# A change to a kernel

A Trainium2 kernel in raw Bass. Each change is traced through the code before it is run; then its result is given, and at the end why.

## The inputs

The reference program's inputs, by name, type and shape:

~~~text
L0_attn_x: float32 [4, 1024, 256]
L0_attn_Wq: float32 [256, 256]
L0_attn_bq: float32 [256]
L0_attn_Wk: float32 [256, 64]
L0_attn_bk: float32 [64]
L0_attn_Wv: float32 [256, 64]
L0_attn_bv: float32 [64]
L0_attn_Wc: float32 [64, 64]
L0_attn_We: float32 [64, 64]
L0_attn_Wo: float32 [256, 256]
L0_attn_bo: float32 [256]
L0_attn_gamma: float32 [256]
L0_attn_beta: float32 [256]
L0_ffn_W_r: float32 [256, 256]
L0_ffn_W_k: float32 [256, 256]
L0_ffn_W_v: float32 [256, 256]
L0_ffn_mu_r: float32 [256]
L0_ffn_mu_k: float32 [256]
~~~

## The kernel

This version passes the check below. Parts that the changes do not touch are left out, as marked.

~~~python
from contextlib import ExitStack
import numpy as np
import concourse.bass as bass
from concourse import mybir
P = 128
ALU = mybir.AluOpType
ACT = mybir.ActivationFunctionType
F32 = mybir.dt.float32
F32R = mybir.dt.float32r
AX_X = mybir.AxisListType.X
LN_EPS = 1e-5
DEN_EPS = 1e-6
def build(nc, x, wq, bq, wk, bk, wv, bv, wc, we, wo, bo, gamma, beta, w_r, w_k, w_v, mu_r, mu_k, out):
    NB, S, D = x.shape
    NC = S // P
    KD = D // P
    G, HD = 4, 16
    KV = G * HD
    HALF = P // 2
    T = NB * P
# ... lines 21 to 23 left out
    with ExitStack() as ctx:
        def sb(name, *shape):
            return ctx.enter_context(nc.sbuf_tensor(name, [P, *shape], F32))
        def parts(name, *shape):
            return [ctx.enter_context(nc.sbuf_tensor(f"{name}_{part}", [P, *shape], F32R)) for part in ("high", "low")]
        def sem(name):
            return ctx.enter_context(nc.semaphore(name))
# ... lines 31 to 35 left out
        ps_w = [bank("ps_w0"), bank("ps_w1")]
        ident = sb("ident", P)
        tri = sb("tri", P)
        causal = sb("causal", HALF)
        head_ones = sb("head_ones", 32)
# ... lines 41 to 46 stand in the diff
        bkv_col = sb("bkv_col", 2)
        wo_sb = sb("wo_sb", 2, D)
        bq_col, neg_bq, bq_1 = sb("bq_col", 2), sb("neg_bq", 2), sb("bq_1", 2)
# ... lines 50 to 53 left out
        x_in = [sb(f"x_in{i}", NB, D) for i in range(2)]
        a_tok = sb("a_tok", NB, D)
        abo_tok = [sb(f"abo_tok{i}", NB, D) for i in range(2)]
        xb_tok = [sb(f"xb_tok{i}", NB, D) for i in range(2)]
        stats0, mv0, rstd0 = sb("stats0", NB, 6), sb("mv0", NB, 2), sb("rstd0", NB)
        aT = sb("aT", KD, T)
        qf = [sb(f"qf{i}", 2, T) for i in range(2)]
# ... lines 61 to 66 left out
        ksum, ksum_carry = sb("ksum", T), sb("ksum_carry", NB)
        prod = sb("prod", 2, T)
        denT, den, rden, rdenT, rden_bc = sb("denT", T), sb("den", NB, 16), sb("rden", NB, 16), ctx.enter_context(nc.sbuf_tensor("rdenT", [P, T], F32R)), sb("rden_bc", 2, T)
        rden_parts = sb("rden_parts", NB, 2, 16)
        dstate = sb("dstate", NB, 2, P)
        state = [sb(f"state{i}", NB, 2, P) for i in range(2)]
        probs = sb("probs", 2, 2, 512)
        y_tok, t_tok, z_tok = sb("y_tok", NB, D), sb("t_tok", NB, D), sb("z_tok", NB, D)
        x2_tok = [sb(f"x2_tok{i}", NB, D) for i in range(2)]
        stats1, mv1, rstd1 = sb("stats1", NB, 6), sb("mv1", NB, 2), sb("rstd1", NB)
        stats2, mv2, rstd2, nbias2 = sb("stats2", NB, 6), sb("mv2", NB, 2), sb("rstd2", NB), sb("nbias2", NB)
        zT = sb("zT", KD, NB, P + 1)
# ... lines 79 to 91 stand in the diff
        wq_in = view(tanh_r, KD * D, KD, D)
        wkvT, bkv_lhs = view(rden_bc, 0, 2, D), view(rden_bc, 2 * D, 2, P)
        wk_in, wv_in = view(rden_bc, 2 * D + 2 * P, KD, KV), view(rden_bc, 2 * D + 2 * P + KD * KV, KD, KV)
        spread = view(y_tok, 0, 2, P)
        wq_p, wo_p = parts("wq", KD, 2, P), parts("wo", 2, D)
        wr_p, wk_p, wv_p = parts("wrT", KD, D), parts("wkT", KD, D), parts("wvT", KD, D)
        aT_p, oT_p = parts("aT", KD, T), parts("oT", 2, NB, 2, HALF)
        xr_p, xk_p, ka_p = parts("xr", KD, NB, P), parts("xk", KD, NB, P), parts("k_act", 2, T)
        kv_in, q_in, ffn_w_in, rows_in = sem("kv_weights_in"), sem("q_weights_in"), sem("ffn_weights_in"), sem("rows_in")
        wq_ready, out_stored = sem("wq_ready"), sem("out_stored")
        x_loaded = [sem("x_loaded0"), sem("x_loaded1")]
        pool_const, dve_const, prep_ps, prep_sb = sem("pool_const"), sem("dve_const"), sem("prep_ps"), sem("prep_sb")
        pool_link, bias_lhs = sem("pool_link"), sem("bias_lhs")
        s_st0, s_rs0, s_a, s_xb, s_ab = sem("stats0_done"), sem("rstd0_done"), sem("a_ready"), sem("xbeta_ready"), sem("abo_ready")
        s_aT_ps, s_aT = sem("aT_ps"), sem("aT_ready")
        s_q_ps, s_nq, s_eq, s_qf = sem("q_ps"), sem("negq"), sem("expq"), sem("qf_ready")
        s_kv_ps, s_kv, s_ek, s_ekm, s_kf = sem("kv_ps"), sem("kv_ready"), sem("expk"), sem("expk_min"), sem("kf_ready")
        s_kT_ps, s_kT, s_ks_ps, s_ks, s_carry = sem("kT_ps"), sem("kT_ready"), sem("ksum_ps"), sem("ksum_ready"), sem("carry_ready")
        s_dS_ps, s_dS, s_mid, s_next = sem("dstate_ps"), sem("dstate_ready"), sem("state_mid"), sem("state_next")
        s_prod, s_den_ps, s_denT, s_dtok_ps, s_den, s_rden = (
            sem("prod_ready"), sem("den_ps"), sem("denT_ready"), sem("dtok_ps"), sem("den_ready"), sem("rden_ready"))
        s_rparts = sem("rden_high_ready")
# ... lines 114 to 119 stand in the diff
        s_y_ps, s_y, s_st1, s_rs1, s_t, s_x2 = (
            sem("y_ps"), sem("y_ready"), sem("stats1_done"), sem("rstd1_done"), sem("t_ready"), sem("x2_ready"))
        s_st2, s_rs2, s_nb, s_z = sem("stats2_done"), sem("rstd2_done"), sem("nbias2_ready"), sem("z_ready")
        s_zT_ps, s_zcar, s_zT, s_dz, s_xk, s_xr = (
            sem("zT_ps"), sem("zshift_ready"), sem("zT_ready"), sem("dz_ready"), sem("xk_ready"), sem("xr_ready"))
        s_k_ps, s_rl, s_ka, s_r_ps, s_th, s_v_ps, s_gt, s_out = (
            sem("k_ps"), sem("relu_ready"), sem("kact_ready"), sem("r_ps"), sem("tanh_ready"), sem("v_ps"),
            sem("gated_ready"), sem("out_ready"))
        first = lambda c: isinstance(c, int) and c == 0
        within = lambda c: not isinstance(c, int) or c < NC
# ... lines 130 to 152 left out
        def _(sp):
            sp.sem_inc(out_stored, 16)
            def load(n, p):
                sp.dma_start(x_in[p][:], chunk_at(x, n * P * D)).then_inc(x_loaded[p], 16)
            def load_ahead(c, p):
                sp.wait_ge(s_xb, c + 1)
                sp.wait_ge(s_a, 4 * c + 4)
# ... lines 160 to 164 left out
            with nc.allow_non_contiguous_dma(reason="bias and mixing vectors, one element a partition"):
                for dst, src in kv_loads:
                    sp.dma_start(dst, src).then_inc(kv_in, 16)
                load(1, 1)
                for dst, src in ffn_loads:
                    sp.dma_start(dst, src).then_inc(ffn_w_in, 16)
                for dst, src in row_loads:
                    sp.dma_start(dst, src).then_inc(rows_in, 16)
# ... lines 173 to 186 left out
        def _(pool):
            links = [0]
            def link(ins):
                links[0] += 1
                ins.then_inc(pool_link, 1)
                pool.wait_ge(pool_link, links[0])
            def rstd(dst, mv, eps, stats_done, stats_value, done, value):
                pool.wait_ge(stats_done, stats_value)
# ... lines 195 to 202 stand in the diff
                nc.gpsimd.tensor_tensor(xb_tok[p][:], x_in[p][:], beta_bc[:].unsqueeze(1).to_broadcast([P, NB, D]),
                                        ALU.add).then_inc(s_xb, 1)
# ... lines 205 to 207 left out
            def split_o(c):
                pool.wait_ge(s_oTh, c + 1)
                for a in range(2):
                    nc.gpsimd.tensor_tensor(oT_p[1][:, a], oT[:, a], oT_p[0][:, a].bitcast(F32), ALU.subtract).then_inc(s_oTl, 1)
            def add_bo(c, p):
                pool.wait_ge(s_a, 4 * c + 4)
                if not isinstance(c, int) or c >= 2:
# ... lines 215 to 223 stand in the diff
                    pool.wait_ge(s_gt, 2 * m + i + 2)
# ... lines 225 to 254 stand in the diff
            link(nc.gpsimd.affine_select(out=ident[:], in_=ident[:], compare_op=ALU.not_equal, fill=1.0, base=0,
                                         pattern=[[-1, P]], channel_multiplier=1))
            link(nc.gpsimd.memset(head_ones[:], 1.0))
            link(nc.gpsimd.affine_select(out=head_ones[:], in_=head_ones[:], compare_op=ALU.is_ge, fill=0.0, base=0,
                                         pattern=[[-16, 32]], channel_multiplier=1))
# ... lines 260 to 265 stand in the diff
                nc.gpsimd.memset(t[:], 0.0)
            norm_x(0)
            link(nc.gpsimd.memset(tri[:], 1.0))
            link(nc.gpsimd.affine_select(out=tri[:], in_=tri[:], compare_op=ALU.is_ge, fill=0.0, base=0,
                                         pattern=[[1, P]], channel_multiplier=-1))
            link(nc.gpsimd.memset(causal[:], 1.0))
            for u in range(2):
                half = causal[HALF * u:HALF * u + HALF, :]
                link(nc.gpsimd.affine_select(out=half, in_=half, compare_op=ALU.is_ge, fill=0.0, base=0,
                                             pattern=[[1, HALF]], channel_multiplier=-1))
            link(nc.gpsimd.memset(head_rep[:], 1.0))
# ... lines 277 to 283 left out
            for part in range(2):
                last = nc.gpsimd.affine_select(out=spr, in_=spr, compare_op=ALU.not_equal, fill=1.0, base=-16 * part,
                                               pattern=[[-8, 2], [-1, 8], [0, HD]], channel_multiplier=1)
                if part == 0:
                    link(last)
# ... lines 289 to 292 left out
            pool.wait_ge(rows_in, ROWS_IN)
            add_bo(0, 0)
# ... lines 295 to 301 stand in the diff
            mm, tr = nc.tensor.matmul, nc.tensor.transpose
            def product(out, lhs, rhs, first_k, last_k):
# ... lines 304 to 306 left out
            def transpose_a(n):
                pe.wait_ge(s_a, 4 * n + 4)
                if not first(n):
                    pe.wait_ge(s_ks, 4 * n)
                for k in range(KD):
                    for b in range(NB):
                        last = tr(ps_x[k][:, b * P:(b + 1) * P], a_tok[:, b, k * P:(k + 1) * P], ident[:])
                    last.then_inc(s_aT_ps, 1)
            def queries(n, a):
                if a == 0:
                    pe.wait_ge(s_aTl, n + 1)
                for k in range(KD):
                    last = product(ps_x[a][:, :], [w[:, k, a, :] for w in wq_p], [t[:, k, :] for t in aT_p],
                                   k == 0, k == KD - 1)
                last.then_inc(s_q_ps, 1)
# ... lines 322 to 327 left out
            def out_projection(m, i, banks):
                if i == 0:
                    pe.wait_ge(s_oTl, 2 * m + 2)
                if banks is ps_w:
                    pe.wait_ge(s_gt, 2 * m + 1)
                for b in (2 * i, 2 * i + 1):
                    for a in range(2):
                        last = product(banks[i][:, (b % 2) * D:(b % 2 + 1) * D], [t[:, a, b, :, :] for t in oT_p],
                                       [w[:, a, :] for w in wo_p], a == 0, a == 1)
                last.then_inc(s_y_ps, 1)
# ... lines 338 to 356 left out
            def scores(c, p, b):
                if b == 0:
                    pe.wait_ge(s_kT, 2 * c + 2)
                    pe.wait_ge(s_dS, c + 1)
                    if not first(c):
                        pe.wait_ge(s_oT, 2 * c)
                else:
                    pe.wait_ge(s_pr, 8 * c + 2 * b)
                for pair in range(2):
                    if pair:
                        if b == 0:
                            pe.wait_ge(s_mid, c + 1)
                        from_state(c, p, b, 0)
                        pe.wait_ge(s_sc, 16 * c + 4 * b + 2)
                    for g in (2 * pair, 2 * pair + 1):
                        for j in range(2):
                            for u in range(2):
                                rows, t0 = slice(32 * g, 32 * g + 32), b * P + HALF * u
                                col = (pair * 2 + j) * P
                                last = mm(ps_z[g % 2][HALF * u:HALF * u + HALF, col:col + P], kfT[rows, j, t0:t0 + HALF],
                                          qf[p][rows, :, t0:t0 + HALF], start=True, stop=True, skip_group_check=True)
                        last.then_inc(s_sc, 1)
# ... lines 379 to 382 left out
            def outputs(c, p, b):
# ... lines 384 to 388 left out
                for j in range(2):
                    for u in range(2):
                        rows = slice(HALF * u, HALF * u + HALF)
                        for g in range(G):
                            col = (g // 2 * 2 + j) * P
                            last = mm(ps_y[u][32 * g:32 * g + 32, cols], v_pad[p][rows, j, b, g, :, :],
                                      probs[rows, b % 2, g % 2, col:col + P], start=False, stop=(j == 1),
                                      skip_group_check=True)
                last.then_inc(s_o, 1)
            def denominators(c):
                pe.wait_ge(s_prod, c + 1)
                if not first(c):
                    pe.wait_ge(s_y, 2 * c)
# ... lines 402 to 415 stand in the diff
                last.then_inc(s_rT_ps, 1)
            def spread_reciprocals(c):
# ... lines 418 to 422 left out
            def transpose_z(m, c):
                pe.wait_ge(s_z, 4 * m + 4)
# ... lines 425 to 431 stand in the diff
                    last.then_inc(s_zT_ps, 1)
            def mix_k(m, c):
# ... lines 434 to 436 left out
                for n in range(2):
                    for k in range(KD):
                        last = product(ps_w[n][:, :], [w[:, k, n * P:(n + 1) * P] for w in wk_p],
                                       [t[:, k, :, :] for t in xk_p], k == 0, k == KD - 1)
                    last.then_inc(s_k_ps, 1)
            def mix_r(m, c):
# ... lines 443 to 447 left out
                else:
                    pe.wait_ge(s_ks, 4 * c + 8)
# ... lines 450 to 455 left out
            def mix_v(m):
                pe.wait_ge(s_kal, 2 * m + 2)
                for b in range(NB):
                    for k in range(KD):
                        last = product(ps_w[b // 2][:, (b % 2) * D:(b % 2 + 1) * D],
# ... lines 461 to 463 left out
                        last.then_inc(s_v_ps, 1)
            def step(c, p, mix):
# ... lines 466 to 489 stand in the diff
                key_sums(c + 1)
                if mix:
                    mix_k(c - 1, c)
                    mix_r(c - 1, c)
                    mix_v(c - 1)
# ... lines 495 to 511 stand in the diff
                pe.wait_ge(s_pr, 8 * c + 8)
                out_projection(c, 0, ps_z)
                out_projection(c, 1, ps_z)
# ... lines 515 to 554 left out
            pe.wait_ge(s_qf, 2)
# ... lines 556 to 561 left out
        def _(act):
            def copy(dst, src, **kw):
                return nc.scalar.activation(dst, src, ACT.Copy, **kw)
            def a_out(n):
                for k in range(KD):
                    act.wait_ge(s_aT_ps, 2 * n + k + 1)
                    copy(aT[:, k, :], ps_x[k][:, :]).then_inc(s_aT, 1)
# ... lines 569 to 579 stand in the diff
            def keys(n):
                act.wait_ge(s_kv, 5 * n + 1)
                nc.scalar.activation(ek[:], kb[:], ACT.Exp).then_inc(s_ek, 1)
            def key_sums(n):
                act.wait_ge(s_kT_ps, n + 1)
                for j in range(2):
                    copy(kfT[:, j, :], ps_x[0][:, :], scale=row_mask[:, j:j + 1]).then_inc(s_kT, 1)
                act.wait_ge(s_ks_ps, n + 1)
                if not first(n):
                    act.wait_ge(s_carry, n)
                for b in range(NB):
                    nc.scalar.activation(ksum[:, b * P:(b + 1) * P], ps_x[1][:, b * P:(b + 1) * P], ACT.Identity,
                                         bias=ksum_carry[:, b:b + 1]).then_inc(s_ks, 1)
                act.wait_ge(s_ks, 4 * n + 4)
                copy(ksum_carry[:], ksum[:].rearrange("p (b t) -> p b t", b=NB)[:, :, P - 1]).then_inc(s_carry, 1)
            def denominators(c):
                act.wait_ge(s_den_ps, c + 1)
                copy(denT[0:64, :], ps_w[0][0:64, :]).then_inc(s_denT, 1)
            def reciprocals(c):
                act.wait_ge(s_rT_ps, c + 1)
                copy(rdenT[0:32, :], ps_w[0][0:32, :]).then_inc(s_rT, 1)
# ... lines 601 to 604 left out
            def split_o(c):
                act.wait_ge(s_oT, 2 * c + 2)
                copy(oT_p[0][:], oT[:]).then_inc(s_oTh, 1)
            def split_x(m, x, high, ready, done):
# ... lines 609 to 641 stand in the diff
                split_x(c, *for_k)
                split_x(c, *for_r)
# ... lines 644 to 650 stand in the diff
            def shift_z(m):
                copy(zT[:, :, :, 0], zT[:, :, :, P]).then_inc(s_zcar, 1)
                act.wait_ge(s_zcar, m + 1)
                if not first(m):
                    act.wait_ge(s_xr, 2 * m)
                for k in range(KD):
                    act.wait_ge(s_zT_ps, 2 * m + k + 1)
                    copy(zT[:, k, :, 1:P + 1], ps_w[k][:, :].rearrange("p (b t) -> p b t", b=NB)).then_inc(s_zT, 1)
            def channel(m):
                for n in range(2):
                    act.wait_ge(s_k_ps, 2 * m + n + 1)
                    nc.scalar.activation(relu_k[:, n, :], ps_w[n][:, :], ACT.Relu).then_inc(s_rl, 1)
                    act.wait_ge(s_rl, 2 * m + n + 1)
                    nc.scalar.activation(ka_p[0][:, n, :], relu_k[:, n, :], ACT.Square).then_inc(s_kah, 1)
                act.wait_ge(s_out, 2 * m + 1)
                for i in range(2):
                    act.wait_ge(s_r_ps, 2 * m + i + 1)
                    nc.scalar.activation(tanh_r[:, i, :], ps_x[i][:, :], ACT.Tanh, scale=0.5).then_inc(s_th, 1)
            with nc.allow_non_contiguous_dma(reason="bias and mixing vectors, one element a partition"):
                for dst, src in q_loads:
                    act.dma_start(dst, src).then_inc(q_in, 16)
# ... lines 672 to 682 left out
                last = copy(wq_p[0][:, k, :, :].rearrange("p a (g m) -> p a g m", g=G),
                            wq_in[:, k, :].rearrange("p (g a m) -> p a g m", g=G, a=2))
# ... lines 685 to 691 stand in the diff
            copy(wv_p[0][:].rearrange("p k n -> p (k n)"), ps_y[1][:, :], scale=0.5).then_inc(prep_sb, 1)
            act.wait_ge(rows_in, ROWS_IN)
# ... lines 694 to 698 left out
        def _(dve):
# ... lines 700 to 703 left out
            def row_stats(src, stats, mv, done, c):
                for b in range(NB):
                    V.bn_stats(stats[:, b, :], src[:, b, :]).then_inc(done, 1)
                dve.wait_ge(done, 8 * c + NB)
                V.memset(wait_carrier[:], 0.0)
                for b in range(NB):
                    V.bn_aggr(mv[:, b, :], stats[:, b, :]).then_inc(done, 1)
            def norm_x(c, p):
                dve.wait_ge(x_loaded[p], 8 * c + (16 if p == 0 else 8))
                row_stats(x_in[p], stats0, mv0, s_st0, c)
            def norm_x_scale(c, p):
                dve.wait_ge(s_st0, 8 * c + 8)
                dve.wait_ge(s_rs0, 2 * c + 2)
                if not first(c):
                    dve.wait_ge(s_aT_ps, 2 * c)
                    dve.wait_ge(s_ab, c)
                for b in range(NB):
                    V.tensor_scalar(a_tok[:, b, :], x_in[p][:, b, :], mv0[:, b, 0:1], rstd0[:, b:b + 1], ALU.subtract,
                                    ALU.mult).then_inc(s_a, 1)
            def keys_values(n, p, bank):
                dve.wait_ge(s_kv_ps, n + 1)
                kv = bank[:, :].rearrange("p (b n) -> p b n", b=NB)
                bias = bkv_bc[:].unsqueeze(1).to_broadcast([P, NB, 2 * KV])
                V.tensor_tensor(kb[:], kv[:, :, 0:KV], bias[:, :, 0:KV], ALU.add).then_inc(s_kv, 1)
                V.tensor_tensor(v_tok[:], kv[:, :, KV:2 * KV], bias[:, :, KV:2 * KV], ALU.add).then_inc(s_kv, 1)
                dve.wait_ge(s_kv, 5 * n + 2)
                V.tensor_copy(v_half[:, :, 1, :], v_tok[:])
                V.tensor_copy(v_half[0:HALF, :, 0, :], v_tok[0:HALF]).then_inc(s_kv, 1)
# ... lines 732 to 734 left out
                for j in range(2):
                    V.scalar_tensor_tensor(out=kf[:, :, j, :], in0=kb[:].rearrange("p b (g d) -> p (b g) d", d=HD),
                                           scalar=1.0, in1=ek[:].rearrange("p b (g d) -> p (b g) d", d=HD),
                                           op0=ALU.add, op1=ALU.max).then_inc(s_kf, 1)
# ... lines 739 to 741 left out
            def queries(n, p):
                for a in range(2):
                    dve.wait_ge(s_eq, 2 * n + a + 1)
                    V.scalar_tensor_tensor(out=qf[p][:, a, :], in0=ps_x[a][:, :], scalar=bq_1[:, a:a + 1],
                                           in1=eq[:, a, :], op0=ALU.add, op1=ALU.max).then_inc(s_qf, 1)
            def add_residual(m, p, i, banks):
                if i == 0:
                    dve.wait_ge(s_ab, m + 1)
                dve.wait_ge(s_y_ps, 2 * m + i + 1)
                V.tensor_tensor(y_tok[:, 2 * i:2 * i + 2, :], banks[i][:, :].rearrange("p (b d) -> p b d", b=2),
                                abo_tok[p][:, 2 * i:2 * i + 2, :], ALU.add).then_inc(s_y, 1)
                if i == 1:
                    dve.wait_ge(s_y, 2 * m + 2)
                    row_stats(y_tok, stats1, mv1, s_st1, m)
            def state_increment(c):
                dve.wait_ge(s_dS_ps, c + 1)
                if not first(c):
                    dve.wait_ge(s_next, c)
                V.tensor_tensor(dstate[:].rearrange("p b u (g j d) -> p (b u g) j d", g=G, j=2),
# ... lines 761 to 773 stand in the diff
                                    ps_z[z][:, :].rearrange("p (r s) -> p r s", s=HALF),
                                    causal[:].unsqueeze(1).to_broadcast([P, 8, HALF]), ALU.mult).then_inc(s_pr, 1)
            def second_residual(m, p):
                dve.wait_ge(s_st1, 8 * m + 8)
                for b in range(NB):
                    V.scalar_tensor_tensor(out=t_tok[:, b, :], in0=y_tok[:, b, :], scalar=mv1[:, b, 0:1], in1=gamma_bc[:],
                                           op0=ALU.subtract, op1=ALU.mult).then_inc(s_t, 1)
                dve.wait_ge(s_rs1, 2 * m + 2)
                dve.wait_ge(s_xb, m + 1)
                if not first(m):
                    dve.wait_ge(s_out, 2 * m - 1)
                for b in range(NB):
                    dve.wait_ge(s_t, 4 * m + b + 1)
                    V.scalar_tensor_tensor(out=x2_tok[p][:, b, :], in0=t_tok[:, b, :], scalar=rstd1[:, b:b + 1],
                                           in1=xb_tok[p][:, b, :], op0=ALU.mult, op1=ALU.add).then_inc(s_x2, 1)
# ... lines 789 to 799 stand in the diff
                                ps_w[1][:, :].rearrange("p (b a n) -> p b a n", b=NB, a=4)[:, :, 0:2, 0:8],
                                DEN_EPS, None, ALU.add).then_inc(s_den, 1)
                dve.wait_ge(s_den, c + 1)
                V.reciprocal(rden[:], den[:]).then_inc(s_rparts, 1)
                dve.wait_ge(s_rparts, 2 * c + 1)
# ... lines 805 to 813 stand in the diff
                    V.tensor_tensor(oT[:, :, :, u, :], ps_y[u][:, :].rearrange("p (b a s) -> p a b s", b=NB, a=2),
                                    rden_bc[:].rearrange("p a (b u s) -> p a b u s", b=NB, u=2)[:, :, :, u, :],
                                    ALU.mult).then_inc(s_oT, 1)
            def token_difference(m):
                dve.wait_ge(s_zT, 2 * m + 2)
                now, before = zT[:, :, :, 1:P + 1], zT[:, :, :, 0:P]
                V.tensor_tensor(dz[:], now.rearrange("p k b t -> p (k b) t"), before.rearrange("p k b t -> p (k b) t"),
                                ALU.subtract).then_inc(s_dz, 1)
            def token_shift(m, dst, mu, done):
                dve.wait_ge(s_dz, m + 1)
                for k in range(KD):
                    V.scalar_tensor_tensor(out=dst[:, k], in0=dz[:, k * NB:(k + 1) * NB, :], scalar=mu[:, k:k + 1],
                                           in1=zT[:, k, :, 0:P], op0=ALU.mult, op1=ALU.add).then_inc(done, 1)
            def split_x(m, x, x_p, high_done, done):
                dve.wait_ge(high_done, m + 1)
                for k in range(KD):
                    V.tensor_tensor(x_p[1][:, k], x[:, k], x_p[0][:, k].bitcast(F32), ALU.subtract).then_inc(done, 1)
            for_k, for_r = (xk, mu_k_col, s_xk), (xr, mu_r_col, s_xr)
            low_k, low_r = (xk, xk_p, s_xkh, s_xkl), (xr, xr_p, s_xrh, s_xrl)
            def square_k(m):
                for i in range(2):
                    dve.wait_ge(s_rl, 2 * m + i + 1)
                    if not first(m) or i:
                        dve.wait_ge(s_kal, 2 * m + i)
                    V.tensor_tensor(k_act[:], relu_k[:, i], relu_k[:, i], ALU.mult).then_inc(s_ka, 1)
                    dve.wait_ge(s_ka, 2 * m + i + 1)
                    dve.wait_ge(s_kah, 2 * m + i + 1)
                    V.tensor_tensor(ka_p[1][:, i], k_act[:], ka_p[0][:, i].bitcast(F32), ALU.subtract).then_inc(s_kal, 1)
            def gate(m):
                dve.wait_ge(s_out, 2 * m + 1)
                for i in range(2):
                    dve.wait_ge(s_th, 2 * m + i + 1)
                    dve.wait_ge(s_v_ps, 2 * m + i + 1)
# ... lines 847 to 900 stand in the diff
                split_x(c - 1, *low_r)
                square_k(c - 1)
                add_residual(c, p, 0, ps_z)
                add_residual(c, p, 1, ps_z)
# ... lines 905 to 911 stand in the diff
                split_x(c, *low_k)
                split_x(c, *low_r)
                square_k(c)
                gate(c)
            norm_x(0, 0)
            dve.wait_ge(pool_const, 1)
            for j in range(2):
                V.tensor_reduce(row_mask[:, j:j + 1], head_ones[:, j:8:2], AX_X, ALU.add)
            dve.wait_ge(q_in, Q_IN)
            V.tensor_scalar(neg_bq[:], bq_col[:], -1.0, None, ALU.mult)
            V.tensor_scalar(bq_1[:], bq_col[:], 1.0, None, ALU.add).then_inc(dve_const, 1)
# ... lines 923 to 936 left out
            keys_values(0, 0, ps_w[0])
            queries(0, 0)
            dve.wait_ge(pool_const, 2)
            V.tensor_copy(spread_r[0:32], spread[0:32]).then_inc(dve_const, 1)
            norm_x_scale(1, 1)
            dve.wait_ge(prep_sb, 4)
            for w, b in ((wr_p, ps_w[1]), (wk_p, ps_y[0])):
                V.tensor_tensor(w[1][:].rearrange("p k n -> p (k n)"), b[:, :],
                                w[0][:].bitcast(F32).rearrange("p k n -> p (k n)"), ALU.subtract).then_inc(weights_low, 1)
            V.scalar_tensor_tensor(out=wv_p[1][:].rearrange("p k n -> p (k n)"), in0=ps_y[1][:, :], scalar=0.5,
                                   in1=wv_p[0][:].bitcast(F32).rearrange("p k n -> p (k n)"), op0=ALU.mult,
# ... lines 948 to 953 stand in the diff
        'L0_ffn_W_v', 'L0_ffn_mu_r', 'L0_ffn_mu_k']
def kernel(**inputs):
# ... lines 956 to 961 left out
    for name in _INS:
        a = _np.ascontiguousarray(inputs[name])
        arrays[f"in_{name}_dram"] = a
        args.append(nc.dram_tensor(f"in_{name}_dram", a.shape, _mybir.dt.from_np(a.dtype), kind="ExternalInput").ap())
# ... lines 966 to 969 left out
~~~

## The check

Each version is built for the chip and then run in the instruction-level simulator with its race detector on. The run must end, and the outputs must be finite and agree with the reference within bounds. A version can fail by a data race, a semaphore race, a deadlock, NaN or inf, wrong values, a read of memory that it has not written, or a refusal by the build. The simulator fills memory that was never written with NaN and refuses most reads of bytes that still belong to an earlier tile. The race detector takes semaphore waits and drains, with what follows from them, as order. Queue order serves between TensorE's matmuls and transposes, except in the row-tile case below; on another engine it does not order a compute instruction's write after an earlier compute instruction's read, whatever the distance. It also counts as data races, when nothing orders them, two engines on one PSUM bank and 32-partition quadrant, reads included; two matmuls from different row tiles of one tiling mode into one bank and quadrant; and two Pool instructions in which different Q7 cores both read or both write the same 16 partitions, the cores being counted from each operand's start partition. A wait on an engine's compute instruction covers its earlier compute instructions. Most reads of SBUF or PSUM bytes last written under another tensor's name are refused, padding included.

## Change 1, to the kernel above

~~~diff
--- before.py
+++ after.py
@@ -41,6 +41,7 @@
         head_rep = sb("head_rep", 2 * NB, P)
         spread_r = ctx.enter_context(nc.sbuf_tensor("spread_r", [P, 2, P], F32R))
         row_mask = sb("row_mask", 2)
+        neg_one, nbias0, neg_mean0, neg_mean2 = sb("neg_one", NB), sb("nbias0", NB), sb("neg_mean0", NB), sb("neg_mean2", NB)
         neg_half, ln_eps = sb("neg_half", NB), sb("ln_eps", NB)
         ones64, wait_carrier = sb("ones64", P), sb("wait_carrier", 1)
         wc_in, we_in = sb("wc_in", 64), sb("we_in", 64)
@@ -79,13 +80,14 @@
         relu_k, k_act = sb("relu_k", 2, T), sb("k_act", T)
         tanh_r, out_tok = sb("tanh_r", 2, 512), sb("out_tok", NB, D)
         def flat(t):
-            return t[:] if len(t.shape) == 2 else t[:].rearrange("p a b -> p (a b)")
+            names = "abcd"[:len(t.shape) - 1]
+            return t[:] if len(names) == 1 else t[:].rearrange(f"p {' '.join(names)} -> p ({' '.join(names)})")
         def view(t, start, *shape):
             part = flat(t)[:, start:start + int(np.prod(shape))]
             names = "abcd"[:len(shape)]
             return part.rearrange(f"p ({' '.join(names)}) -> p {' '.join(names)}", **dict(zip(names, shape)))
         eq = view(prod, 0, 2, T)
-        oT = view(t_tok, 0, 2, NB, 2, HALF)
+        oT = view(probs, 2 * 512, 2, NB, 2, HALF)
         dz, xk, xr = view(t_tok, 0, KD * NB, P), view(y_tok, 0, KD, NB, P), view(z_tok, 0, KD, NB, P)
         gated = tanh_r
         ffn_in = [view(relu_k, 0, KD, D), view(relu_k, KD * D, KD, D), view(tanh_r, 0, KD, D)]
@@ -114,6 +116,7 @@
         s_aTh, s_aTl, s_oTh, s_oTl = sem("aT_high"), sem("aT_low"), sem("oT_high"), sem("oT_low")
         s_xkh, s_xkl, s_xrh, s_xrl, s_kah, s_kal = (
             sem("xk_high"), sem("xk_low"), sem("xr_high"), sem("xr_low"), sem("kact_high"), sem("kact_low"))
+        s_nb0 = sem("nbias0_ready")
         wo_high, weights_low = sem("wo_high"), sem("weights_low")
         s_rT_ps, s_rT, s_rb_ps, s_rb = sem("rdenT_ps"), sem("rdenT_ready"), sem("rdenbc_ps"), sem("rdenbc_ready")
         s_sc, s_pr, s_o, s_oT = sem("scores_ps"), sem("probs_ready"), sem("o_ps"), sem("oT_ready")
@@ -195,8 +198,17 @@
                 nc.gpsimd.tensor_tensor(dst[:], mv[:, :, 1], eps[:], ALU.add).then_inc(done, 1)
                 pool.wait_ge(done, value)
                 nc.gpsimd.tensor_tensor(dst[:], dst[:], neg_half[:], ALU.pow).then_inc(done, 1)
+            def negative_mean(dst, mv, rstd_, nbias, half, rstd_done, rstd_value, done, value):
+                if half == 0:
+                    nc.gpsimd.tensor_tensor(dst[:], mv[:, :, 0], neg_one[:], ALU.mult).then_inc(done, 1)
+                else:
+                    pool.wait_ge(rstd_done, rstd_value)
+                    pool.wait_ge(done, value)
+                    nc.gpsimd.tensor_tensor(nbias[:], dst[:], rstd_[:], ALU.mult).then_inc(done, 1)
             def norm_x(n):
                 rstd(rstd0, mv0, ln_eps, s_st0, 8 * n + 8, s_rs0, 2 * n + 1)
+                for half in range(2):
+                    negative_mean(neg_mean0, mv0, rstd0, nbias0, half, s_rs0, 2 * n + 2, s_nb0, 2 * n + 1)
             def add_beta(n, p):
                 if not isinstance(n, int) or n >= 2:
                     pool.wait_ge(s_x2, 4 * n - 4)
@@ -215,9 +227,17 @@
                     pool.wait_ge(s_y, 2 * c - 2)
                 nc.gpsimd.tensor_tensor(abo_tok[p][:], a_tok[:], bo_bc[:].unsqueeze(1).to_broadcast([P, NB, D]),
                                         ALU.add).then_inc(s_ab, 1)
-            def mix_norms(m):
+            def first_norm(m):
                 rstd(rstd1, mv1, ln_eps, s_st1, 8 * m + 8, s_rs1, 2 * m + 1)
+            def second_norm(m):
                 rstd(rstd2, mv2, ln_eps, s_st2, 8 * m + 8, s_rs2, 2 * m + 1)
+                for half in range(2):
+                    negative_mean(neg_mean2, mv2, rstd2, nbias2, half, s_rs2, 2 * m + 2, s_nb, 2 * m + 1)
+            def denominator_terms(c, p):
+                pool.wait_ge(s_ks, 4 * c + 4)
+                pool.wait_ge(s_qf, 2 * c + 2)
+                nc.gpsimd.tensor_tensor(prod[:], qf[p][:], ksum[:].unsqueeze(1).to_broadcast([P, 2, T]),
+                                        ALU.mult).then_inc(s_prod, 1)
             def finish(m, p):
                 pool.wait_ge(out_stored, 16 * m + 16)
                 for i in range(2):
@@ -225,30 +245,33 @@
                     nc.gpsimd.tensor_tensor(out_tok[:, 2 * i:2 * i + 2, :],
                                             gated[:, i].rearrange("p (b d) -> p b d", b=2),
                                             x2_tok[p][:, 2 * i:2 * i + 2, :], ALU.add).then_inc(s_out, 1)
-            def states(n, p):
+            def next_state(n, p):
                 pool.wait_ge(s_dS, n + 1)
                 if not first(n):
                     pool.wait_ge(s_next, n)
-                nc.gpsimd.tensor_tensor(state[p][:, :, 1, :], state[p][:, :, 0, :], dstate[:, :, 0, :],
-                                        ALU.add).then_inc(s_mid, 1)
                 nc.gpsimd.tensor_tensor(state[1 - p][:, :, 0, :], state[p][:, :, 0, :], dstate[:, :, 1, :],
                                         ALU.add).then_inc(s_next, 1)
             def step(c, p, mix):
+                if mix:
+                    first_norm(c - 1)
                 split_a(c + 1)
                 if mix:
-                    mix_norms(c - 1)
+                    second_norm(c - 1)
                 add_bo(c + 1, 1 - p)
                 add_beta(c + 1, 1 - p)
-                states(c + 1, 1 - p)
+                denominator_terms(c + 1, 1 - p)
                 split_o(c)
+                next_state(c + 1, 1 - p)
                 if within(c + 2):
                     norm_x(c + 2)
                 if mix:
                     finish(c - 1, 1 - p)
             def finale(c, p):
-                mix_norms(c - 1)
+                first_norm(c - 1)
+                second_norm(c - 1)
                 split_o(c)
-                mix_norms(c)
+                first_norm(c)
+                second_norm(c)
                 finish(c - 1, 1 - p)
                 finish(c, p)
             link(nc.gpsimd.memset(ident[:], 0.0))
@@ -260,6 +283,7 @@
             link(nc.gpsimd.affine_select(out=head_ones[:], in_=head_ones[:], compare_op=ALU.is_ge, fill=0.0, base=15,
                                          pattern=[[16, 32]], channel_multiplier=-1))
             link(nc.gpsimd.memset(ln_eps[:], LN_EPS))
+            link(nc.gpsimd.memset(neg_one[:], -1.0))
             nc.gpsimd.memset(neg_half[:], -0.5).then_inc(pool_const, 1)
             pool.wait_ge(pool_const, 1)
             for t in (zT, state[0], denT):
@@ -295,7 +319,8 @@
             add_beta(0, 0)
             pool.wait_ge(wo_high, 1)
             nc.gpsimd.tensor_tensor(wo_p[1][:], wo_sb[:], wo_p[0][:].bitcast(F32), ALU.subtract).then_inc(weights_low, 1)
-            states(0, 0)
+            denominator_terms(0, 0)
+            next_state(0, 0)
             steps(pool, step, finale)
         @block.tensor
         def _(pe):
@@ -402,14 +427,14 @@
                 for a in range(2):
                     last = mm(ps_w[0][32 * a:32 * a + 32, :], head_ones[:], prod[:, a, :], start=True, stop=True)
                 last.then_inc(s_den_ps, 1)
-            def denominators_by_token(c):
+            def denominators_by_token(c, mix):
+                if mix:
+                    pe.wait_ge(s_zT, 2 * c)
                 pe.wait_ge(s_denT, c + 1)
                 for b in range(NB):
                     last = tr(ps_w[1][:, b * P:(b + 1) * P], denT[:, b * P:(b + 1) * P], ident[:])
                 last.then_inc(s_dtok_ps, 1)
-            def reciprocals(c, mix):
-                if mix:
-                    pe.wait_ge(s_zT, 2 * c)
+            def reciprocals(c):
                 pe.wait_ge(s_rden, c + 1)
                 for b in range(NB):
                     last = tr(ps_w[0][0:32, b * P:(b + 1) * P], rden_parts[:, b, :, :], ident[:])
@@ -425,7 +450,7 @@
                 if c is None:
                     pe.wait_ge(s_gt, 2 * m + 1)
                 else:
-                    pe.wait_ge(s_den, c + 1)
+                    pe.wait_ge(s_denT, c + 1)
                 for k in range(KD):
                     for b in range(NB):
                         last = tr(ps_w[k][:, b * P:(b + 1) * P], z_tok[:, b, k * P:(k + 1) * P], ident[:])
@@ -466,24 +491,23 @@
                 scores(c, p, 0)
                 if mix:
                     out_projection(c - 1, 0, ps_w)
+                    out_projection(c - 1, 1, ps_w)
+                scores(c, p, 1)
                 transpose_a(c + 1)
-                scores(c, p, 1)
-                if mix:
-                    out_projection(c - 1, 1, ps_w)
                 outputs(c, p, 0)
                 denominators(c)
                 scores(c, p, 2)
                 queries(c + 1, 0)
                 outputs(c, p, 1)
                 queries(c + 1, 1)
-                denominators_by_token(c)
+                if mix:
+                    transpose_z(c - 1, c)
                 scores(c, p, 3)
-                if mix:
-                    transpose_z(c - 1, c)
+                denominators_by_token(c, mix)
                 outputs(c, p, 2)
-                reciprocals(c, mix)
                 pe.wait_ge(s_qf, 2 * c + 4)
                 keys_values(c + 1, ps_x[0])
+                reciprocals(c)
                 outputs(c, p, 3)
                 spread_reciprocals(c)
                 state_increments(c + 1)
@@ -495,17 +519,17 @@
             def finale(c, p):
                 scores(c, p, 0)
                 out_projection(c - 1, 0, ps_w)
+                out_projection(c - 1, 1, ps_w)
                 scores(c, p, 1)
-                out_projection(c - 1, 1, ps_w)
                 outputs(c, p, 0)
                 denominators(c)
                 scores(c, p, 2)
                 outputs(c, p, 1)
-                denominators_by_token(c)
+                transpose_z(c - 1, c)
                 scores(c, p, 3)
+                denominators_by_token(c, True)
                 outputs(c, p, 2)
-                transpose_z(c - 1, c)
-                reciprocals(c, True)
+                reciprocals(c)
                 outputs(c, p, 3)
                 spread_reciprocals(c)
                 mix_k(c - 1, c)
@@ -569,11 +593,12 @@
                 for k in range(KD):
                     act.wait_ge(s_aT, 2 * n + k + 1)
                     copy(aT_p[0][:, k, :], aT[:, k, :]).then_inc(s_aTh, 1)
-            def queries(n):
+            def queries_out(n):
                 for a in range(2):
                     act.wait_ge(s_q_ps, 2 * n + a + 1)
                     nc.scalar.activation(eq[:, a, :], ps_x[a][:, :], ACT.Relu, bias=neg_bq[:, a:a + 1],
                                          scale=-1.0).then_inc(s_nq, 1)
+            def queries_exp(n):
                 for a in range(2):
                     act.wait_ge(s_nq, 2 * n + a + 1)
                     nc.scalar.activation(eq[:, a, :], eq[:, a, :], ACT.Exp, scale=-1.0).then_inc(s_eq, 1)
@@ -609,33 +634,44 @@
                 act.wait_ge(ready, 2 * m + 2)
                 copy(high[:], x[:]).then_inc(done, 1)
             for_k, for_r = (xk, xk_p[0], s_xk, s_xkh), (xr, xr_p[0], s_xr, s_xrh)
+            def normalise_x(n, p):
+                act.wait_ge(x_loaded[p], 8 * n + (16 if p == 0 else 8))
+                act.wait_ge(s_rs0, 2 * n + 2)
+                act.wait_ge(s_nb0, 2 * n + 2)
+                act.wait_ge(s_aT_ps, 2 * n)
+                act.wait_ge(s_ab, n)
+                for b in range(NB):
+                    nc.scalar.activation(a_tok[:, b, :], x_in[p][:, b, :], ACT.Identity, bias=nbias0[:, b:b + 1],
+                                         scale=rstd0[:, b:b + 1]).then_inc(s_a, 1)
             def step(c, p, mix):
                 a_out(c + 1)
                 denominators(c)
-                queries(c + 1)
+                queries_out(c + 1)
                 if mix:
                     normalise_z(c - 1, 1 - p)
+                queries_exp(c + 1)
+                if mix:
                     shift_z(c - 1)
+                    split_x(c - 1, *for_k)
                 reciprocals(c)
                 keys(c + 1)
-                if mix:
-                    split_x(c - 1, *for_k)
                 spread_reciprocals(c)
                 key_sums(c + 1)
                 if mix:
                     split_x(c - 1, *for_r)
+                    channel(c - 1)
                 split_o(c)
-                if mix:
-                    channel(c - 1)
+                if within(c + 2):
+                    normalise_x(c + 2, p)
             def finale(c, p):
                 denominators(c)
                 normalise_z(c - 1, 1 - p)
                 shift_z(c - 1)
+                split_x(c - 1, *for_k)
                 reciprocals(c)
-                split_x(c - 1, *for_k)
+                split_x(c - 1, *for_r)
                 spread_reciprocals(c)
                 split_o(c)
-                split_x(c - 1, *for_r)
                 channel(c - 1)
                 normalise_z(c, p)
                 shift_z(c)
@@ -644,7 +680,7 @@
                 channel(c)
             def normalise_z(m, p):
                 act.wait_ge(s_rs2, 2 * m + 2)
-                act.wait_ge(s_nb, m + 1)
+                act.wait_ge(s_nb, 2 * m + 2)
                 for b in range(NB):
                     nc.scalar.activation(z_tok[:, b, :], x2_tok[p][:, b, :], ACT.Identity, bias=nbias2[:, b:b + 1],
                                          scale=rstd2[:, b:b + 1]).then_inc(s_z, 1)
@@ -685,7 +721,8 @@
             last.then_inc(wq_ready, 1)
             keys(0)
             act.wait_ge(dve_const, 1)
-            queries(0)
+            queries_out(0)
+            queries_exp(0)
             act.wait_ge(prep_ps, 4)
             copy(wr_p[0][:].rearrange("p k n -> p (k n)"), ps_w[1][:, :])
             copy(wk_p[0][:].rearrange("p k n -> p (k n)"), ps_y[0][:, :])
@@ -761,13 +798,11 @@
                                 ps_z[1][:, :].rearrange("p (r d) -> p r d", d=HD).unsqueeze(2).to_broadcast([P, 32, 2, HD]),
                                 head_rep[:].rearrange("p r (g j d) -> p (r g) j d", g=G, j=2),
                                 ALU.mult).then_inc(s_dS, 1)
-            def denominator_terms(c, p):
-                dve.wait_ge(s_ks, 4 * c + 4)
-                dve.wait_ge(s_qf, 2 * c + 2)
-                V.tensor_tensor(prod[:], qf[p][:], ksum[:].unsqueeze(1).to_broadcast([P, 2, T]), ALU.mult).then_inc(s_prod, 1)
             def mask(c, b):
                 if not (first(c) and b < 2):
                     dve.wait_ge(s_o, 4 * c + b - 1)
+                if b == 1 and not first(c):
+                    dve.wait_ge(s_oTl, 2 * c)
                 for z in range(2):
                     dve.wait_ge(s_sc, 16 * c + 4 * b + z + 3)
                     V.tensor_tensor(probs[:, b % 2, z, :].rearrange("p (r s) -> p r s", s=HALF),
@@ -789,11 +824,6 @@
             def second_stats(m, p):
                 dve.wait_ge(s_x2, 4 * m + 4)
                 row_stats(x2_tok[p], stats2, mv2, s_st2, m)
-            def second_bias(m):
-                dve.wait_ge(s_st2, 8 * m + 8)
-                dve.wait_ge(s_rs2, 2 * m + 2)
-                V.scalar_tensor_tensor(out=nbias2[:], in0=mv2[:, :, 0], scalar=-1.0, in1=rstd2[:], op0=ALU.mult,
-                                       op1=ALU.mult).then_inc(s_nb, 1)
             def reciprocal(c):
                 dve.wait_ge(s_dtok_ps, c + 1)
                 V.tensor_scalar(den[:].rearrange("p b (a n) -> p b a n", a=2),
@@ -805,9 +835,12 @@
                 V.tensor_copy(rden_parts[:, :, 0, :].bitcast(F32R), rden[:]).then_inc(s_rparts, 1)
                 dve.wait_ge(s_rparts, 2 * c + 2)
                 V.tensor_tensor(rden_parts[:, :, 1, :], rden[:], rden_parts[:, :, 0, :], ALU.subtract).then_inc(s_rden, 1)
+            def middle_state(n, p):
+                dve.wait_ge(s_dS, n + 1)
+                if not first(n):
+                    dve.wait_ge(s_next, n)
+                V.tensor_tensor(state[p][:, :, 1, :], state[p][:, :, 0, :], dstate[:, :, 0, :], ALU.add).then_inc(s_mid, 1)
             def divide(c):
-                if not first(c):
-                    dve.wait_ge(s_xr, 2 * c)
                 dve.wait_ge(s_o, 4 * c + 4)
                 dve.wait_ge(s_rb, 2 * c + 2)
                 for u in range(2):
@@ -847,54 +880,46 @@
                     V.scalar_tensor_tensor(out=gated[:, i, :], in0=tanh_r[:, i, :], scalar=1.0, in1=ps_w[i][:, :],
                                            op0=ALU.add, op1=ALU.mult).then_inc(s_gt, 1)
             def step(c, p, mix):
-                denominator_terms(c, p)
                 mask(c, 0)
                 if mix:
                     add_residual(c - 1, 1 - p, 0, ps_w)
+                    add_residual(c - 1, 1 - p, 1, ps_w)
                 mask(c, 1)
                 if mix:
-                    add_residual(c - 1, 1 - p, 1, ps_w)
                     second_residual(c - 1, 1 - p)
                     second_stats(c - 1, 1 - p)
                 mask(c, 2)
-                if mix:
-                    second_bias(c - 1)
-                reciprocal(c)
                 queries(c + 1, 1 - p)
-                mask(c, 3)
                 if mix:
                     token_difference(c - 1)
                     token_shift(c - 1, *for_k)
+                reciprocal(c)
+                mask(c, 3)
                 keys_values(c + 1, 1 - p, ps_x[0])
                 if mix:
                     split_x(c - 1, *low_k)
                     token_shift(c - 1, *for_r)
+                    split_x(c - 1, *low_r)
+                    square_k(c - 1)
                 divide(c)
-                if mix:
-                    split_x(c - 1, *low_r)
                 state_increment(c + 1)
+                middle_state(c + 1, 1 - p)
+                if mix:
+                    gate(c - 1)
                 if within(c + 2):
                     norm_x(c + 2, p)
-                if mix:
-                    square_k(c - 1)
-                if within(c + 2):
-                    norm_x_scale(c + 2, p)
-                if mix:
-                    gate(c - 1)
             def finale(c, p):
-                denominator_terms(c, p)
                 mask(c, 0)
                 add_residual(c - 1, 1 - p, 0, ps_w)
+                add_residual(c - 1, 1 - p, 1, ps_w)
                 mask(c, 1)
-                add_residual(c - 1, 1 - p, 1, ps_w)
                 second_residual(c - 1, 1 - p)
+                second_stats(c - 1, 1 - p)
                 mask(c, 2)
-                second_stats(c - 1, 1 - p)
+                token_difference(c - 1)
+                token_shift(c - 1, *for_k)
                 reciprocal(c)
                 mask(c, 3)
-                second_bias(c - 1)
-                token_difference(c - 1)
-                token_shift(c - 1, *for_k)
                 token_shift(c - 1, *for_r)
                 split_x(c - 1, *low_k)
                 divide(c)
@@ -905,7 +930,6 @@
                 second_residual(c, p)
                 second_stats(c, p)
                 gate(c - 1)
-                second_bias(c)
                 token_difference(c)
                 token_shift(c, *for_k)
                 token_shift(c, *for_r)
@@ -948,6 +972,7 @@
                                    op1=ALU.subtract).then_inc(weights_low, 1)
             dve.wait_ge(rows_in, ROWS_IN)
             state_increment(0)
+            middle_state(0, 0)
             steps(dve, step, finale)
 _INS = ['L0_attn_x', 'L0_attn_Wq', 'L0_attn_bq', 'L0_attn_Wk', 'L0_attn_bk', 'L0_attn_Wv', 'L0_attn_bv', 'L0_attn_Wc',
         'L0_attn_We', 'L0_attn_Wo', 'L0_attn_bo', 'L0_attn_gamma', 'L0_attn_beta', 'L0_ffn_W_r', 'L0_ffn_W_k',
~~~

### Trace

1. Hunks in order.
- New SBUF tiles `neg_one`, `nbias0`, `neg_mean0`, `neg_mean2`, [P,4] each.
- `flat` takes up to four free dims. `oT` moves from `t_tok` to `probs` elements 1024..2047.
- New semaphore `s_nb0`.
- Pool gains `negative_mean` and `denominator_terms`. `mix_norms` is split in two, and `states` keeps only `next_state`.
- Pool `step` is reordered, and `finale` and prologue change.
- PE: `denominators_by_token` takes the `s_zT` wait, `transpose_z` waits `s_denT`, and the order in `step` and `finale` changes (`ps_w`, `ps_x`).
- ACT: `queries` is split, `normalise_x` is added, `channel` precedes `split_o`, and `s_nb` is waited at 2m+2.
- DVE: `denominator_terms`, `second_bias` and the in-loop `norm_x_scale` go. `middle_state` arrives, `mask` gains an `s_oTl` wait, `divide` loses `s_xr`, and the order changes.

2. Is the `oT` view in range? `probs` holds 2*2*512 = 2048 elements and `oT` needs 2*4*2*64 = 1024 from 1024, so it ends at 2048. It is exactly `probs[:, 1]`. The rearrange in `flat` becomes "p a b c -> p (a b c)", which is legal, and the tensor name is the same for both uses.

3. Is `probs[:, 1]` free when `divide(c)` writes it? `outputs(c,p,3)` reads it, and `dve.wait_ge(s_o, 4 * c + 4)` covers that. The next overwrite is `mask(c+1,1)`. With c+1=1 it waits `s_oTl` 2, the two increments of Pool `split_o(0)`; with 2 it waits 4. Pool itself waited `s_oTh`, so the ACT read is ordered as well. `mask(c,3)` comes before `divide(c)`, and the `s_o` wait orders those two writes. The finale uses the same `mask`.

4. Does removing `s_xr` from `divide` expose `t_tok`? `dz` now shares `t_tok` only with the residual. `second_residual(m)` overwrites it after `token_shift(m-1)` on the same DVE. That needs more than queue order. ACT `split_x` waits `s_xr` 2m, and DVE `split_x` follows `s_xrh`. The chain reaches DVE before the write.

5. `prod` and `eq` are the same bytes. `denominator_terms(c+1)` on Pool waits `s_qf` 2c+4, so DVE's two reads of `eq` are over. ACT's next `queries_out(c+2)` follows its own wait on `s_den_ps` c+2, which is PE's read of `prod`. `ksum` read by Pool is rewritten by ACT `key_sums(c+2)`, also after that wait. For c=0, `denominator_terms(0,0)` waits 4 and 2, which match.

6. States. DVE `middle_state(n)` waits `s_dS` n+1 and `s_next` n; for n=0 the zeroed `state[0]` is covered by `pool_const` 2. `next_state(c+1)` overwrites the slot that chunk c's `from_state` reads. It waits `s_dS` c+2, which follows `state_increments(c+1)`, placed after `outputs(c,p,3)`. DVE's own read of `dstate` before the next `state_increment` is ordered by `s_mid` into PE and back by `s_dS_ps`. That closes.

7. `normalise_x(n,p)`, n=2 in step 0: `x_loaded[0]` 32 is two loads, and `s_rs0` 6 and `s_nb0` 6 are three norms of two. `s_aT_ps` 4 and `s_ab` 2 free `a_tok`. An odd n=3 waits 32 on `x_loaded[1]`, again two loads. For `nbias0` and `rstd0`, the next Pool `norm_x(n+1)` follows `add_bo(n)`, which waits `s_a` 4n+4. `load_ahead` also waits `s_a`, so `x_in` is not refilled early. The activation takes [P,1] bias and scale operands, which ScalarE allows.

8. `negative_mean` writes `neg_mean0`, raising `s_nb0` to 2n+1, waits that value and `s_rs0` 2n+2, then writes `nbias0`. The next trip's write of `neg_mean0` follows the internal `s_rs0` wait on a later Pool instruction, so it is ordered. `neg_one` is set before `pool_const` 1.

9. Does the new Pool read of `mv0[:, :, 0]` race with DVE's next `bn_aggr`? For n=2 onward, `s_nb0` leads to ACT, `s_a`, PE and DVE `queries`, before DVE `norm_x(n+1)`. For n=1 it is ordered through Pool's later `s_prod`. For n=0, DVE `norm_x_scale(0,0)` waits only `s_rs0` 2, which is raised by the `pow` before this read. DVE `norm_x(1,1)` then rewrites `mv0`. Its place and the waits ahead of it are in lines 923 to 936, which are left out, so this stays open as a risk. The `mv2` case closes: `s_nb` leads to `s_z`, `s_zT` and `token_difference`, ahead of the next `second_stats`.

10. Banks `ps_w`. `out_projection(c-1,0/1)` waits `s_gt` for the last gate. `denominators(c)` waits `s_y` 2c, so both residual reads are over. `transpose_z` waits `s_denT` c+1, so ACT has left `ps_w[0]`. `denominators_by_token` with mix waits `s_zT` 2c, both copies out, before it touches `ps_w[1]`; `reciprocals` comes later on PE and inherits that. For c=0 there is no mix and no z. For `ps_x`, `transpose_a(c+1)` follows `out_projection`, whose `s_gt` implies the tanh reads.

11. Deadlock, middle step c. DVE `mask0` and both residuals need PE `scores0` and both projections, which come before `scores1`. Pool `first_norm` feeds `second_residual`; `split_a` needs `a_out`, after `transpose_a`. `second_stats` feeds `second_norm`, `normalise_z` and `transpose_z`, all before `scores(c,3)`, which needs only `mask(c,2)`. DVE `queries` needs `queries_exp`, after `normalise_z`, which is already fed. DVE `reciprocal` precedes `mask(c,3)`, and PE issues `denominators_by_token` after `scores(c,3)` and before `outputs(c,p,3)`, so there is no cycle.

12. Later in the step DVE `square_k(c-1)` stands before `divide(c)`. It needs ACT `channel`, now before `split_o`, and PE `mix_k`. The printed PE waits up to `mix_v` name no `s_oT` of this chunk, and `mix_r` needs `split_x(low_r)`, also moved before `divide`. `channel` waits `s_out` 2m+1, from the previous `finish`. Pool's `split_o(c)` then proceeds.

13. Finale. ACT's `split_x(for_r)` before `spread_reciprocals` needs `token_shift(for_r)`, which DVE issues before `divide`. `token_difference` before `reciprocal` needs `transpose_z`, before `scores(c,3)`. Pool's second `first_norm(c)` follows `split_o(c)`. Counts on `s_nb` are two a chunk, read as 2m+2. The growth in SBUF is a few small tiles.

14. Weighing. No printed line shows a cycle, an uncovered overwrite or a wrong value. The riskiest new access of the steady loop is `oT` over `probs[:, 1]`, closed by `dve.wait_ge(s_oTl, 2 * c)`. The remaining doubt is the prologue read of `mv0` by `negative_mean` at n=0, which would be a data race if the omitted lines give no order. On the printed lines a pass is the forecast.

Verdict before the run: it passes the check (chance of passing: 62 in 100).

### Result

The version failed with a data race.

~~~text
RaceCondition: Single-core race (core 0)
WRITE(mv0) without proper synchronization with prior op READ(mv0) which is Pool instruction #19, but this WRITE is only synchronized with Pool instructions through #18.
Prior Instruction I-184 :  PL TensorTensor out=[dt.float32@neg_mean0_set:[[4, 128], [1, 4]]] in=[dt.float32@mv0_set:[[8, 128], [2, 4]], dt.float32@neg_one_set:[[4, 128], [1, 4]]] op=AluOpType.mult  update:S[nbias0_ready]++1
Current Instruction I-3212 : DVE BNStatsAggregate out=[dt.float32@mv0_set:[[8, 128], [1, 2]]] in=[dt.float32@stats0_set:[[24, 128], [1, 6]]]  update:S[stats0_done]++1
~~~

## Trying a fix

Step 9 of the trace left this open. Pool #19 is the n=0 read of `mv0` into `neg_mean0`; DVE I-3212, writing `mv0`, is ordered only through #18. Before rewriting `mv0`, DVE must wait on `s_nb0`; `norm_x` is where every chunk does so.

~~~diff
--- before.py
+++ after.py
@@ -748,4 +748,6 @@
             def norm_x(c, p):
                 dve.wait_ge(x_loaded[p], 8 * c + (16 if p == 0 else 8))
+                if not first(c):
+                    dve.wait_ge(s_nb0, 2 * c)
                 row_stats(x_in[p], stats0, mv0, s_st0, c)
             def norm_x_scale(c, p):
~~~

Pool raises `s_nb0` twice a chunk, so `2 * c` covers the preceding chunk's `mv0` read before `bn_aggr` writes. Pool's next increments follow this chunk's statistics and cannot race with the wait. A cycle is unlikely, since chunk c-1's Pool work needs nothing from `norm_x(c, p)`; its prologue order is left out. The main risk is a second fault in the broad reordering, hidden by this early stop, though the printed chains appear closed. Chance of passing: 73 in 100.

The patched version passed the check.

The run confirms that `dve.wait_ge(s_nb0, 2 * c)` closes the race; the patched version was not run on a chip. It cures the fault and keeps the whole change. Even `2 * c - 1` would cover the read, so the wait also holds DVE for the `nbias0` product. It precedes `bn_stats`, which leaves `mv0` alone, so that overlap is given up too; a place before `bn_aggr` would keep it.

## Why change 1 failed

The deciding rule, from the check and the message, is that a wait on an engine's compute instruction covers it and its earlier compute instructions, never a later one. Before the change, Pool's one read of `mv0` was the `add` ahead of `pow`, so `s_rs0` covered it.

On a chip the engines are unsynchronised, so an overlap is possible. Its value is dead by the code, though: ACT reads `nbias0` only in `normalise_x(c + 2, p)`, n≥2. Chunks 0 and 1 use DVE's `norm_x_scale`, so outputs should survive (not run).

The trace in hindsight. Step 9 reached the right access pair but left it open, and step 14 turned the doubt into a pass. That assumed some other DVE wait would reach the Pool read. Printed code spoke against it: `norm_x` waits for no Pool semaphore, no DVE line names `s_nb0`, and DVE's `pool_const` 2 wait comes only after `queries(0, 0)`. `norm_x(1, 1)` was likely issued before that, since no call of it is printed between there and `norm_x_scale(1, 1)`; the left-out lines would settle its place.

Step 9's steady-loop chain through `s_nb0`, `s_a`, PE and `queries` holds, and so does its `mv2` chain through `s_z` and `s_zT`. In the steady loop the patched version's `s_nb0` wait therefore adds no order that the read of `mv0` lacked; the prologue needs it. The trace also missed that `nbias0` of chunks 0 and 1 is never read.

To carry over. When a change appends a read of a buffer after the instruction whose semaphore licenses its overwrite, find the writer's next overwrite, prologue included, and require a wait, direct or through a chain of other engines, that reaches the new read.
